# A change to a kernel

A Trainium2 kernel in raw Bass. Each change is traced through the code before it is run; then its result is given, and at the end why.

## The inputs

From the reference program:

~~~python
kernel_name = 'mk_cond_resid_d2_seqx_r4_60f772'
~~~

The reference program's inputs, by name, type and shape:

~~~text
x: float32 [4, 512, 512]
cond_2048: float32 [4, 512]
L0_cond_W_emb: float32 [512, 1024]
L0_cond_b_emb: float32 [1024]
L0_cond_g_norm: float32 [512]
L0_cond_W_qkv: float32 [512, 1536]
L0_cond_g_q: float32 [32]
L0_cond_g_k: float32 [32]
L0_cond_W_out: float32 [512, 512]
L1_cond_W_ih: float32 [512, 1536]
L1_cond_W_hh: float32 [512, 1536]
L1_cond_b_ih: float32 [1536]
L1_cond_b_hh: float32 [1536]
~~~

## The kernel

This version passes the check below. Parts that the changes do not touch are left out, as marked.

~~~python
from contextlib import ExitStack
import concourse.bass as bass
from concourse import mybir
ALU = mybir.AluOpType
ACT = mybir.ActivationFunctionType
F32 = mybir.dt.float32
F32R = mybir.dt.float32r
AX_X = mybir.AxisListType.X
P = 128
B, T, D = 4, 512, 512
HEADS = 16
DH = D // HEADS
KT = D // P
TT = T // P
G = HEADS // 4
EPS = 1e-6
BLK = P // B
QD = 32
N_TILES = G * TT
N_QUADS = G * TT
LAG = 6
N_SLOTS = N_QUADS + LAG + 1
N_BLK = T // BLK
RING = 44
HIST = 16
ENTRY = 3 * 17
GCOL = 3 * P
LEAD = 12
WAVE = BLK // 2
ADD = 8
def attention_gru_kernel(nc, x, cond, W_emb, b_emb, g_norm, W_qkv, g_q, g_k, W_out,
                         W_ih, W_hh, b_ih, b_hh, out):
    with ExitStack() as ctx:
        def sb(name, shape):
            return ctx.enter_context(nc.sbuf_tensor(name, shape, F32))
        def sem(name):
            return ctx.enter_context(nc.semaphore(name))
# ... lines 38 to 41 left out
        ident_r = ctx.enter_context(nc.sbuf_tensor("ident_r", [P, P], F32R))
# ... lines 43 to 48 left out
        b_in = sb("b_in", [P, GCOL])
        b_hid = sb("b_hid", [P, GCOL])
# ... lines 51 to 72 left out
        out_rows = xb_flat[:, 0:D]
# ... lines 74 to 82 left out
        with ExitStack() as attention_only:
            stacks = attention_only.enter_context(nc.sbuf_tensor("stacks", [P, 2, 2, 4, T], F32R))
            probs = attention_only.enter_context(nc.sbuf_tensor("probs", [P, 4, T], F32))
            probsT = attention_only.enter_context(nc.sbuf_tensor("probsT", [P, 4, TT, P], F32))
            v_sb = attention_only.enter_context(nc.sbuf_tensor("v_sb", [P, G, TT, P], F32))
            xnT = attention_only.enter_context(nc.sbuf_tensor("xnT", [P, KT, T], F32))
            split = attention_only.enter_context(nc.sbuf_tensor("split", [P, 2, 4, 4, DH], F32R))
            sq = attention_only.enter_context(nc.sbuf_tensor("sq", [P, 2, 2 * P], F32))
            embT = sq[:, 0, :]
            wout = attention_only.enter_context(nc.sbuf_tensor("wout", [P, KT, D], F32))
        seeds = sb("seeds", [P, RING, GCOL])
        gi_image = sb("gi_image", [P, 2 * B, GCOL])
        gi_spill = nc.dram_tensor("gi_spill", (P, 2 * B, GCOL), F32, kind="Internal").ap()
        ps = ctx.enter_context(nc.psum_tensor("ps", [P, 8, 512], F32))
        SC, PO, PJ, PM = (0, 1, 2, 3), 4, (5, 6), 7
        pj = lambda n: SC[n] if n < 4 else PJ[n % 2]
        X_BANKS = (PO, PJ[0], PJ[1], PM)
        GI_BANKS, ROW_BANK = (6, 7), 7
        (ld_cond, ld_emb, ld_wqkv, ld_wout, ld_wih, ld_whh, ld_bias, ld_gi_early, ld_gi_late, ld_x, ld_g, st_gi, st_out) = (
            sem(n) for n in ("ld_cond", "ld_emb", "ld_wqkv", "ld_wout", "ld_wih", "ld_whh", "ld_bias", "ld_gi_early", "ld_gi_late",
                             "ld_x", "ld_g", "st_gi", "st_out"))
        s = {n: sem(n) for n in (
            "ident_zero", "ident_ready", "identr_ready", "emb_done", "bemb1", "gn_ready", "pm_zero", "embT_done", "mod_ready", "gk_ready",
            "ssq_done", "rstd_done", "modb_ready", "xr_ready", "xn_ps", "xnT_dve", "xnT_act", "x_ps",
            "xT_ready", "out_sent", "pool_waited",
            "proj_done", "sq_done", "ss_done", "recip_done", "half_ready", "norm_done", "high_done", "split_ready", "ms_done", "qkms_done", "qkrs_done", "qn_done", "tq_done", "tk_done", "qT_ready", "kT_ready",
            "s_done", "max_done", "exp_done", "pt_done", "ptev_dve", "ptev_act",
            "rexp_done", "rtr_done", "r_ready", "pv_done", "oT_ready", "ox_ready", "y_done", "x1_ready",
            "bias_ready", "image_clear", "seeds_clear", "hid_n_ready", "pairs_ready", "banks_open", "gi_done", "gi_evac", "seeded", "h_a", "h_b",
            "r_sum", "zna_sum", "znb_sum", "rT_ready", "znaT_ready", "znbT_ready", "tr_done", "r_ready_gru", "va_done", "vb_done",
            "tza_done", "tzb_done", "za_done", "zb_done", "na_done", "nb_done", "out_added", "rows_ps", "rows_ready")}
        def step_banks(step):
            first = 3 * (step % 2)
            return first, first + 1, first + 2
        def seed_parts(wave):
            first = wave * WAVE % RING
            count = min(WAVE, RING - first)
            done = wave % 2 * WAVE
            return [part for part in ((first, done, count), (0, done + count, WAVE - count)) if part[2] > 0]
        ld_gi = (ld_gi_early, ld_gi_late)
        def gi_landed(wave):
            return 16 * sum(4 * len(seed_parts(w)) for w in range(wave % 2, wave + 1, 2))
        def elements(step, half):
            first = step % HIST * ENTRY + 3 + 24 * half
            return hist_flat[:, first:first + 24]
        def next_elements(step, half):
            first = (step + 1) % HIST * ENTRY + 3 + 24 * half - 1
            return hist_flat[:, first:first + 24]
        block = ctx.enter_context(nc.Block())
        @block.sync
        def _(sp):
            nat = lambda w: w.rearrange("(k p) n -> p k n", p=P)
            sp.dma_start(xb[:], x[0].rearrange("(t p) f -> p t f", p=P)).then_inc(ld_x, 16)
            sp.dma_start(wemb, nat(W_emb)).then_inc(ld_emb, 16)
            sp.wait_ge(ld_emb, 16)
            sp.dma_start(wqkv[:], nat(W_qkv)).then_inc(ld_wqkv, 16)
            for b in range(B):
                sp.wait_ge(s["xT_ready"], (b * KT + KT))
                if b < B - 1:
                    sp.dma_start(xb[:], x[b + 1].rearrange("(t p) f -> p t f", p=P)).then_inc(ld_x, 16)
            def send_gi(n):
                sp.wait_ge(s["gi_evac"], 3 * B * (n + 1))
                if n > 0:
                    sp.wait_ge(ld_gi_early, gi_landed(2 * n - 2))
                    sp.wait_ge(ld_gi_late, gi_landed(2 * n - 1))
                sp.dma_start(gi_spill, gi_image[:]).then_inc(st_gi, 16)
                sp.wait_ge(st_gi, 16 * (n + 1))
                for wave in (2 * n, 2 * n + 1):
                    if n > 0:
                        sp.wait_ge(s["seeded"], (wave + 1) * WAVE - RING)
                    for first, done, count in seed_parts(wave):
                        for j in range(4):
                            sp.dma_start(seeds[QD * j:QD * j + 2 * B, first:first + count, :],
                                         gi_spill[QD * j + done:QD * j + done + count].rearrange("t r n -> r t n")
                                         ).then_inc(ld_gi[wave % 2], 16)
            def send_rows(m):
                sp.wait_ge(s["rows_ready"], KT * (m + 1))
                for b in range(B):
                    sp.dma_start(out[b, m * BLK:m * BLK + BLK, :], out_rows[BLK * b:BLK * b + BLK, :]).then_inc(st_out, 16)
            sp.wait_ge(s["seeds_clear"], 2)
            send_gi(0)
            for m in range(N_BLK):
                if m + 1 < N_BLK:
                    send_gi(m + 1)
                if m > 0:
                    send_rows(m - 1)
            send_rows(N_BLK - 1)
            sp.wait_ge(st_out, 16 * B * N_BLK)
        @block.gpsimd
        def _(pool):
            def await_on_pool(semaphore, value):
                pool.wait_ge(semaphore, value)
                pool.sem_inc(s["pool_waited"], 1)
            nc.gpsimd.memset(ident[:], 0.0).then_inc(s["ident_zero"], 1)
            pool.wait_ge(s["ident_zero"], 1)
            nc.gpsimd.affine_select(out=ident[:], in_=ident[:], compare_op=ALU.not_equal, fill=1.0, base=0,
                                    pattern=[[-1, P]], channel_multiplier=1).then_inc(s["ident_ready"], 1)
            nc.gpsimd.memset(half_neg[:], -0.5).then_inc(s["half_ready"], 1)
            def rms_of_rows(batch):
                await_on_pool(s["ssq_done"], (batch + 1))
                nc.gpsimd.tensor_scalar(ms[:], ssq[:], D * EPS, None, ALU.add).then_inc(s["ms_done"], 1)
                await_on_pool(s["ms_done"], (batch + 1))
                nc.gpsimd.tensor_tensor(rstd[:], ms[:], half_neg[:, 0:TT], ALU.pow).then_inc(s["rstd_done"], 1)
            await_on_pool(s["half_ready"], 1)
            rms_of_rows(0)
            pool.dma_start(wout[:], W_out.rearrange("(k p) n -> p k n", p=P)).then_inc(ld_wout, 16)
            pool.dma_start(wih[:], W_ih.rearrange("(k p) n -> p k n", p=P)).then_inc(ld_wih, 16)
            for j in range(4):
                quarter = slice(QD * j, QD * j + QD)
                for tile, source in ((b_in, b_ih), (b_hid, b_hh)):
                    pool.dma_start(tile[quarter, :].rearrange("p (n x) -> p n x", x=QD),
                                   source.rearrange("(n j x) -> j n x", j=4, x=QD)[j].partition_broadcast(QD)
                                   ).then_inc(ld_bias, 16)
            await_on_pool(s["gk_ready"], 1)
            for b in range(B):
                for n in range(N_TILES):
                    n1 = (b * N_TILES + (n + 1))
                    await_on_pool(s["ss_done"], n1)
                    nc.gpsimd.tensor_scalar(qk_ms[:, n % 2], qk_ss[:, n % 2], DH * EPS, None, ALU.add).then_inc(s["qkms_done"], 1)
                    await_on_pool(s["qkms_done"], n1)
                    nc.gpsimd.tensor_tensor(qk_rs[:, n % 2], qk_ms[:, n % 2], half_neg[:], ALU.pow).then_inc(s["qkrs_done"], 1)
                    await_on_pool(s["qkrs_done"], n1)
                    nc.gpsimd.tensor_tensor(norm_qk[:, n % 2].rearrange("p (h d) -> p h d", d=DH),
                                            g_row[:].rearrange("p a h d -> p (a h) d"),
                                            qk_rs[:, n % 2, :].unsqueeze(2).broadcast_to([P, 8, DH]), ALU.mult).then_inc(s["norm_done"], 1)
                if b < B - 1:
                    rms_of_rows(b + 1)
                await_on_pool(s["oT_ready"], (b * G + (G + 1)))
                await_on_pool(s["xT_ready"], (b * KT + KT))
                nc.gpsimd.tensor_tensor(xT[:].rearrange("p k t -> p (k t)"), xT[:].rearrange("p k t -> p (k t)"),
                                        oT[:].rearrange("p k t -> p (k t)"), ALU.add).then_inc(s["ox_ready"], 1)
            nc.gpsimd.memset(seeds[:, RING // 2:RING, :], 0.0).then_inc(s["seeds_clear"], 1)
            await_on_pool(s["proj_done"], B * N_TILES)
            pool.dma_start(whh[:], W_hh.rearrange("(k p) n -> p k n", p=P)).then_inc(ld_whh, 16)
        @block.tensor
        def _(pe):
            def transpose(dst, src):
                return nc.tensor.transpose(dst, src, ident[:])
            pe.wait_ge(ld_cond, 16 * (KT + 2))
            pe.wait_ge(ld_emb, 16)
            pe.wait_ge(s["pm_zero"], 1)
            for k in range(KT):
# ... lines 225 to 232 left out
            for b in range(B):
# ... lines 234 to 240 left out
                for c in range(KT):
                    for t in range(TT):
                        last = transpose(ps[:, X_BANKS[c], P * t:P * t + P], xb[:, t, P * c:P * c + P])
                    last.then_inc(s["x_ps"], 1)
                pe.wait_ge(ld_wqkv, 16)
                def transpose_stack(qk, i, bank):
                    for hh in range(4):
                        last = nc.tensor.transpose(ps[:, bank, P * hh:P * hh + P].bitcast(F32R),
                                                   split[:, qk, hh].rearrange("p c d -> p (c d)"), ident_r[:])
                    last.then_inc(s[("tq_done", "tk_done")[qk]], 1)
                for slot in range(N_SLOTS):
                    n, i, m = slot, slot - 2, slot - LAG
                    def transpose_rexp():
                        pe.wait_ge(s["rexp_done"], (b * N_QUADS + m))
                        transpose(ps[:, PJ[slot % 2], 3 * P:4 * P], rexp[:]).then_inc(s["rtr_done"], 1)
                    def project(k):
                        g, t = divmod(n, TT)
                        return nc.tensor.matmul(ps[:, pj(n), 0:3 * P], xnT[:, k, P * t:P * t + P],
                                                wqkv[:, k, :].rearrange("p (a g n) -> p a g n", a=3, g=G)[:, :, g, :],
                                                start=(k == 0), stop=(k == KT - 1))
                    def transpose_q():
                        pe.wait_ge(s["kT_ready"], (b * N_TILES + i))
                        pe.wait_ge(s["split_ready"], (b * N_TILES + (i + 1)))
                        transpose_stack(0, i, PM)
# ... lines 265 to 324 left out
                    if slot < LAG and 0 <= i:
# ... lines 326 to 331 left out
                        transpose_stack(1, i, PO)
                pe.wait_ge(ld_wout, 16)
                pe.wait_ge(s["oT_ready"], (b * G + (G + 1)))
                for c in range(KT):
# ... lines 336 to 338 left out
                    last.then_inc(s["y_done"], 1)
            pe.wait_ge(ld_wih, 16)
            pe.wait_ge(ld_whh, 16)
            def gi_piece(k, gates, b, block_no, bank):
                first, width = (0, 2 * P) if gates == GATES_RZ else (2 * P, P)
                for j in range(4):
                    last = nc.tensor.matmul(ps[QD * j:QD * j + QD, bank, first:first + width],
                                            x1T[:, k, b, BLK * block_no:BLK * block_no + BLK],
                                            gate_cols(wih[:, k, :], gates, j), start=(k == 0), stop=(k == KT - 1),
                                            tile_position=(0, QD * j))
                return last
            GATES_RZ, GATE_N = slice(0, 2), 2
            PIECES = [[(k, GATES_RZ)] for k in range(KT)] + [[(0, GATE_N), (1, GATE_N)], [(2, GATE_N), (3, GATE_N)]]
            def hidden_side(bank, gates, chunks, step, half):
                for k in (2 * half, 2 * half + 1):
                    first = step % HIST * ENTRY + 3 * (1 + B * k) + 1
                    for j in range(4):
                        weights = whh[:, k, :].rearrange("p (g c j x) -> p g c j x", c=KT, j=4, x=QD)[:, gates, chunks, j, :]
                        last = nc.tensor.matmul(ps[QD * j:QD * j + B, bank, 0:P],
                                                hist_flat[:, first:first + 3 * B - 2:3], weights,
                                                start=False, stop=False, skip_group_check=True, tile_position=(0, QD * j))
                return last
            R_GATE, ZN_GATES = 0, slice(1, 3)
            ALL_CHUNKS, CHUNKS_A, CHUNKS_B = slice(0, 4), slice(0, 2), slice(2, 4)
            pe.wait_ge(s["x1_ready"], (B + 1) * KT)
            for bank in range(6):
                for j in range(4):
                    last = nc.tensor.matmul(ps[QD * j:QD * j + B, bank, 0:P], ident[:, 0:B], ident[:],
                                            start=True, stop=True, tile_position=(0, QD * j))
            last.then_inc(s["banks_open"], 1)
            for n, b in ((0, 0), (0, 1), (0, 2), (0, 3), (1, 0), (1, 1)):
                if B * n + b >= 2:
                    pe.wait_ge(s["gi_evac"], 3 * (B * n + b - 1))
                for piece in PIECES:
                    for k, gates in piece:
                        last = gi_piece(k, gates, b, n, GI_BANKS[b % 2])
                last.then_inc(s["gi_done"], 1)
            def rows_of_block(m, c):
                for b in range(B):
                    last = nc.tensor.matmul(ps[BLK * b:BLK * b + BLK, ROW_BANK, P * c:P * c + P],
                                            x1T[:, c, b, BLK * m:BLK * m + BLK], ident[:], start=True, stop=True,
                                            tile_position=(0, BLK * b))
                return last
            for step in range(T):
                m, u = divmod(step, BLK)
                r_bank, zna_bank, znb_bank = step_banks(step)
                pe.wait_ge(s["h_a"], step + 1)
                pe.wait_ge(s["seeded"], step + 1)
                hidden_side(r_bank, R_GATE, ALL_CHUNKS, step, 0)
                hidden_side(zna_bank, ZN_GATES, CHUNKS_A, step, 0)
                pe.wait_ge(s["h_b"], step + 1)
                hidden_side(r_bank, R_GATE, ALL_CHUNKS, step, 1).then_inc(s["r_sum"], 1)
                hidden_side(zna_bank, ZN_GATES, CHUNKS_A, step, 1).then_inc(s["zna_sum"], 1)
                hidden_side(znb_bank, ZN_GATES, CHUNKS_B, step, 0)
                hidden_side(znb_bank, ZN_GATES, CHUNKS_B, step, 1).then_inc(s["znb_sum"], 1)
                ahead, q = divmod(step + LEAD, BLK)
                n = ahead + 1
                if n < N_BLK and q < 6 * B and step + LEAD >= 12:
                    b, i = divmod(q, 6)
                    if i == 0:
                        pe.wait_ge(s["gi_evac"], 3 * (B * n + b - 1))
                        if b == 1 and n >= 3:
                            pe.wait_ge(s["rows_ready"], KT * (n - 2))
                    for k, gates in PIECES[i]:
                        last = gi_piece(k, gates, b, n, GI_BANKS[b % 2])
                    if i == 5:
                        last.then_inc(s["gi_done"], 1)
                if m > 0 and 15 <= u < 15 + KT:
                    if u == 15:
                        pe.wait_ge(s["out_added"], BLK // ADD * m)
                        if m + 1 == N_BLK:
                            pe.wait_ge(s["rows_ready"], KT * (m - 1))
                        else:
                            pe.wait_ge(s["gi_evac"], 3 * B * (m + 2))
                    rows_of_block(m - 1, u - 15).then_inc(s["rows_ps"], 1)
            pe.wait_ge(s["out_added"], T // ADD)
            pe.wait_ge(s["rows_ready"], KT * (N_BLK - 1))
            for c in range(KT):
                rows_of_block(N_BLK - 1, c).then_inc(s["rows_ps"], 1)
        @block.scalar
        def _(act):
            for k in range(KT):
                act.dma_start(condT[:, k, :], cond[:, P * k:P * k + P].rearrange("b p -> p b"),
                             allow_slow_non_contiguous=True).then_inc(ld_cond, 16)
            act.dma_start(bembT[:], b_emb.rearrange("(k p) -> p k", p=P), allow_slow_non_contiguous=True).then_inc(ld_cond, 16)
            act.dma_start(gnT[:], g_norm.rearrange("(k p) -> p k", p=P), allow_slow_non_contiguous=True).then_inc(ld_cond, 16)
            for hh in range(4):
                act.dma_start(g_row[:, 0, hh, :], g_q.partition_broadcast(P)).then_inc(ld_g, 16)
                act.dma_start(g_row[:, 1, hh, :], g_k.partition_broadcast(P)).then_inc(ld_g, 16)
            def sum_squares():
                for t in range(TT):
                    last = nc.scalar.activation(xr[:, t, :], xb[:, t, :], ACT.Square, accum_out=ssq[:, t:t + 1])
                last.then_inc(s["ssq_done"], 1)
            act.wait_ge(ld_x, 16)
            sum_squares()
            act.wait_ge(ld_g, 128)
            nc.scalar.mul(g_row[:, 1], g_row[:, 1], DH ** 0.5).then_inc(s["gk_ready"], 1)
            for b in range(B):
# ... lines 437 to 441 left out
                for c in range(KT):
                    act.wait_ge(s["x_ps"], (b * KT + (c + 1)))
                    if c == 0:
                        act.wait_ge(s["x1_ready"], (b * KT + KT))
                    nc.scalar.activation(xT[:, c, :], ps[:, X_BANKS[c], :], ACT.Copy).then_inc(s["xT_ready"], 1)
                for slot in range(N_SLOTS):
                    j, i, m = slot - 1, slot - 2, slot - LAG
                    if 0 <= j < N_TILES:
# ... lines 450 to 454 left out
                        nc.scalar.activation(sq[:, j % 2, :], ps[:, pj(j), 0:2 * P], ACT.Square).then_inc(s["sq_done"], 1)
                    def evacuate_stack(qk, i, bank):
                        g, t = divmod(i, TT)
                        act.wait_ge(s[("tq_done", "tk_done")[qk]], (b * N_TILES + (i + 1)))
                        nc.scalar.activation(stacks[:, g % 2, qk, :, P * t:P * t + P],
                                             ps[:, bank, :].rearrange("p (h t) -> p h t", h=4),
                                             ACT.Copy).then_inc(s[("qT_ready", "kT_ready")[qk]], 1)
                    if 3 <= slot <= LAG:
                        evacuate_stack(0, slot - 3, PM)
# ... lines 464 to 466 left out
                    if 0 <= m - 1 < N_QUADS:
                        g, q = divmod(m - 1, TT)
                        act.wait_ge(s["rtr_done"], (b * N_QUADS + m))
                        nc.scalar.activation(rT_sb[:, g % 2, P * q:P * q + P], ps[:, PJ[slot % 2], 3 * P:4 * P],
                                             ACT.Copy).then_inc(s["r_ready"], 1)
                    if 0 <= m < N_QUADS:
                        for hh in range(4):
# ... lines 474 to 479 left out
                        for hh in (2, 3):
                            act.wait_ge(s["pt_done"], (b * (4 * N_QUADS) + (4 * m + hh + 1)))
                            nc.scalar.activation(probsT[:, hh, :, :].rearrange("p k q -> p (k q)"), ps[:, SC[hh], :],
                                                 ACT.Copy).then_inc(s["ptev_act"], 1)
                if b < B - 1:
                    act.wait_ge(ld_x, (b * 16 + 32))
                    sum_squares()
            def seed(step):
                nc.scalar.activation(ps[:, 3 * (step % 2):3 * (step % 2) + 3, 0:P],
                                     seeds[:, step % RING, :].rearrange("p (u n) -> p u n", u=3),
                                     ACT.Copy).then_inc(s["seeded"], 1)
            def copy_rows(c):
                nc.scalar.activation(out_rows[:, P * c:P * c + P], ps[:, ROW_BANK, P * c:P * c + P],
                                     ACT.Copy).then_inc(s["rows_ready"], 1)
            act.wait_ge(s["banks_open"], 1)
            act.wait_ge(s["pairs_ready"], 1)
            act.wait_ge(ld_gi_early, gi_landed(0))
            seed(0)
            seed(1)
            for step in range(T):
                m, u = divmod(step, BLK)
                act.wait_ge(s["rT_ready"], step + 1)
                nc.scalar.activation(r_pair[:, :, 1].rearrange("p (c b) -> p c b", b=B), rT[:].rearrange("p (c r) -> p c r", r=QD)[:, :, 0:B],
# ... lines 503 to 511 left out
                    act.wait_ge(s[v_name], step + 1)
                    nc.scalar.activation(elements(step, half).rearrange("p (e s) -> p e s", s=3)[:, :, 0:3:2],
                                         v_pair[:, 8 * half:8 * half + 8, 1].unsqueeze(2).broadcast_to([P, 8, 2]),
                                         ACT.Tanh).then_inc(s[n_name], 1)
                if step + 2 < T:
                    if (step + 2) % WAVE == 0:
                        act.wait_ge(ld_gi[(step + 2) // WAVE % 2], gi_landed((step + 2) // WAVE))
                    seed(step + 2)
                if m > 0 and 20 <= u < 20 + KT:
                    c = u - 20
                    if c == 0:
                        act.wait_ge(st_out, 16 * B * (m - 1))
                    act.wait_ge(s["rows_ps"], KT * (m - 1) + KT)
                    copy_rows(c)
            act.wait_ge(st_out, 16 * B * (N_BLK - 1))
            for c in range(KT):
                act.wait_ge(s["rows_ps"], KT * N_BLK)
                copy_rows(c)
        @block.vector
        def _(dve):
# ... lines 532 to 534 left out
            def over_rms(batch):
                dve.wait_ge(s["rstd_done"], (batch + 1))
                for t in range(TT):
                    nc.vector.tensor_scalar(xr[:, t, :], xb[:, t, :], rstd[:, t:t + 1], None, ALU.mult).then_inc(s["xr_ready"], 1)
            nc.vector.memset(ps[:, PM, :], 0.0).then_inc(s["pm_zero"], 1)
            dve.wait_ge(s["ident_ready"], 1)
            nc.vector.tensor_copy(ident_r[:], ident[:]).then_inc(s["identr_ready"], 1)
            dve.wait_ge(ld_cond, 16 * (KT + 2))
            nc.vector.tensor_scalar_add(bembT[:, 0:KT], bembT[:, 0:KT], 1.0).then_inc(s["bemb1"], 1)
            nc.vector.tensor_scalar_mul(gnT[:], gnT[:], D ** 0.5).then_inc(s["gn_ready"], 1)
# ... lines 545 to 557 left out
            for b in range(B):
# ... lines 559 to 581 left out
                for slot in range(N_SLOTS):
# ... lines 583 to 602 left out
                    if 0 <= m < N_QUADS:
# ... lines 604 to 606 left out
                        nc.vector.tensor_copy(rexp[:].rearrange("p (h d) -> p h d", d=DH),
                                              recip[:].unsqueeze(2).broadcast_to([P, 4, DH])).then_inc(s["rexp_done"], 1)
                    if 0 <= m - 1 < N_QUADS and (m - 1) % TT == TT - 1:
                        dve.wait_ge(s["pv_done"], (b * N_QUADS + m))
                        dve.wait_ge(s["r_ready"], (b * N_QUADS + m))
                        nc.vector.tensor_tensor(oT[:, (m - 1) // TT, :], ps[:, PO, :], rT_sb[:, (m - 1) // TT % 2, :], ALU.mult).then_inc(s["oT_ready"], 1)
                if b < B - 1:
                    over_rms(b + 1)
                else:
                    nc.vector.memset(seeds[:, 0:RING // 2, :], 0.0).then_inc(s["seeds_clear"], 1)
                dve.wait_ge(s["ox_ready"], (b + 1))
                for c in range(KT):
                    dve.wait_ge(s["y_done"], (b * KT + (c + 1)))
                    nc.vector.tensor_tensor(x1T[:, c, bass.ds(b, 1), :], ps[:, SC[c]:SC[c] + 1, :], xT[:, c:c + 1, :],
                                            ALU.add).then_inc(s["x1_ready"], 1)
            dve.wait_ge(ld_bias, 16 * 8)
            nc.vector.tensor_tensor(b_in[:, 0:2 * P], b_in[:, 0:2 * P], b_hid[:, 0:2 * P], ALU.add).then_inc(s["bias_ready"], 1)
            halves = lambda ap: ap.rearrange("p (h n) -> p h n", h=2)
            gate_of_row = lambda row, g: gi_image[:, row, P:3 * P].rearrange("p (h g n) -> p h g n", h=2, g=2)[:, :, g, :]
            nc.vector.memset(gi_image[:], 0.0).then_inc(s["image_clear"], 1)
            dve.wait_ge(s["image_clear"], 1)
            for b in range(B):
                nc.vector.tensor_copy(gate_of_row(b, 1), halves(b_hid[:, 2 * P:3 * P]))
            nc.vector.memset(r_pair[:], 0.0)
            nc.vector.memset(z_trip[:, :, 0], 0.0)
            nc.vector.memset(hist_flat, 0.0).then_inc(s["hid_n_ready"], 1)
            dve.wait_ge(s["hid_n_ready"], 1)
            nc.vector.tensor_copy(hist[:, 0, 1:17, 1], condT[:].rearrange("p k b -> p (k b)"))
            nc.vector.memset(z_trip[:, :, 1], -1.0).then_inc(s["pairs_ready"], 1)
            dve.wait_ge(s["pairs_ready"], 1)
            dve.sem_inc(s["h_a"], 1)
            dve.sem_inc(s["h_b"], 1)
            def evacuate_gi(b, part, bank):
                psum = ps[:, bank, P * part:P * part + P]
                bias = b_in[:, P * part:P * part + P]
                if part == 0:
                    op = nc.vector.tensor_tensor(gi_image[:, b, 0:P], psum, bias, ALU.add)
                else:
                    op = nc.vector.tensor_tensor(gate_of_row((b, B + b)[part - 1], part - 1), halves(psum), halves(bias), ALU.add)
                op.then_inc(s["gi_evac"], 1)
            def add_out(first):
                at = first % HIST
                entries = (at + 1) % HIST
                x1_part = x1T[:].rearrange("p c b t -> p (c b) t")[:, :, first:first + ADD]
                if entries + ADD <= HIST:
                    pieces = ((0, ADD, entries),)
                else:
                    pieces = ((0, HIST - entries, entries), (HIST - entries, ADD, 0))
                for lo, hi, entry in pieces:
                    h_part = hist[:, entry:entry + hi - lo, 1:17, 1].rearrange("p t e -> p e t")
                    last = nc.vector.tensor_tensor(x1_part[:, :, lo:hi], x1_part[:, :, lo:hi], h_part, ALU.add)
                last.then_inc(s["out_added"], 1)
            for n, b in ((0, 0), (0, 1), (0, 2), (0, 3), (1, 0)):
                dve.wait_ge(s["gi_done"], B * n + b + 1)
                if n == 1:
                    dve.wait_ge(st_gi, 16)
                for part in range(3):
                    evacuate_gi(b, part, GI_BANKS[b % 2])
            for step in range(T):
                m, u = divmod(step, BLK)
                r_bank, zna_bank, znb_bank = step_banks(step)
                def transpose_zn(half, bank):
                    return nc.vector.transpose(
                        znT[:, half, :].rearrange("p (r k b s) -> p k r s b", r=4, k=4, b=B, s=2), ps[:, bank, 0:P])
                def candidate(half):
                    first = 16 * half
                    return nc.vector.tensor_tensor_scan(
                        v_pair[:].rearrange("p e s -> p (e s)")[:, first:first + 16],
                        r_pair[:].rearrange("p e s -> p (e s)")[:, first:first + 16],
                        znT[:, half, 16:32], 0.0, ALU.mult, ALU.add)
                def z_gate(half):
                    return nc.vector.tensor_scalar(z_trip[:, 8 * half:8 * half + 8, 2], t_z[:, half, :], 0.5, 0.5,
                                                   ALU.mult, ALU.add)
                def new_state(half):
                    return nc.vector.tensor_tensor_scan(
                        next_elements(step, half), z_trip[:].rearrange("p e s -> p (e s)")[:, 24 * half:24 * half + 24],
                        elements(step, half), 0.0, ALU.mult, ALU.add)
                dve.wait_ge(s["r_sum"], step + 1)
                nc.vector.transpose(rT[:], ps[:, r_bank, 0:P]).then_inc(s["rT_ready"], 1)
                dve.wait_ge(s["zna_sum"], step + 1)
                transpose_zn(0, zna_bank).then_inc(s["znaT_ready"], 1)
                dve.wait_ge(s["r_ready_gru"], step + 1)
                dve.wait_ge(s["znaT_ready"], step + 1)
# ... lines 690 to 693 left out
                dve.wait_ge(s["za_done"], step + 1)
                new_state(0).then_inc(s["h_a"], 1)
                dve.wait_ge(s["znb_sum"], step + 1)
                transpose_zn(1, znb_bank).then_inc(s["znbT_ready"], 1)
                dve.wait_ge(s["znbT_ready"], step + 1)
                candidate(1).then_inc(s["vb_done"], 1)
                dve.wait_ge(s["tzb_done"], step + 1)
                z_gate(1).then_inc(s["zb_done"], 1)
                dve.wait_ge(s["nb_done"], step + 1)
                dve.wait_ge(s["zb_done"], step + 1)
                new_state(1).then_inc(s["h_b"], 1)
                ahead, q = divmod(step + LEAD - 6, BLK)
                b, part = divmod(q, 6)
                n = ahead + 1
                if n < N_BLK and b < B and part < 3 and step + LEAD - 6 >= 6:
                    if part == 0:
                        dve.wait_ge(s["gi_done"], B * n + b + 1)
                        if b == 0:
                            dve.wait_ge(st_gi, 16 * n)
                    evacuate_gi(b, part, GI_BANKS[b % 2])
                if step % ADD == 1 and step > ADD:
                    dve.wait_ge(s["h_a"], step)
                    dve.wait_ge(s["h_b"], step)
                    add_out(step - 1 - ADD)
            dve.wait_ge(s["h_a"], T + 1)
            dve.wait_ge(s["h_b"], T + 1)
            add_out(T - ADD)
_INS = ["x", "cond_2048", "L0_cond_W_emb", "L0_cond_b_emb", "L0_cond_g_norm", "L0_cond_W_qkv", "L0_cond_g_q",
        "L0_cond_g_k", "L0_cond_W_out", "L1_cond_W_ih", "L1_cond_W_hh", "L1_cond_b_ih", "L1_cond_b_hh"]
def kernel(**inputs):
# ... lines 724 to 729 left out
    for name in _INS:
        a = _np.ascontiguousarray(inputs[name])
        arrays[f"in_{name}"] = a
        args.append(nc.dram_tensor(f"in_{name}", a.shape, _mybir.dt.from_np(a.dtype), kind="ExternalInput").ap())
    args.append(nc.dram_tensor("out_0", (B, T, D), F32, kind="ExternalOutput").ap())
# ... lines 735 to 738 left out
~~~

## The check

Each version is built for the chip and then run in the instruction-level simulator with its race detector on. The run must end, and the outputs must be finite and agree with the reference within bounds. A version can fail by a data race, a semaphore race, a deadlock, NaN or inf, wrong values, a read of memory that it has not written, or a refusal by the build. The simulator fills memory that was never written with NaN and refuses most reads of bytes that still belong to an earlier tile.

## Change 1, to the kernel above

~~~diff
--- before.py
+++ after.py
@@ -21,12 +21,13 @@
 LAG = 6
 N_SLOTS = N_QUADS + LAG + 1
 N_BLK = T // BLK
-RING = 44
+RING = 36
 HIST = 16
 ENTRY = 3 * 17
 GCOL = 3 * P
 LEAD = 12
-WAVE = BLK // 2
+WAVE = 8
+FETCH_LEAD = 17
 ADD = 8
 def attention_gru_kernel(nc, x, cond, W_emb, b_emb, g_norm, W_qkv, g_q, g_k, W_out,
                          W_ih, W_hh, b_ih, b_hh, out):
@@ -91,15 +92,15 @@
             embT = sq[:, 0, :]
             wout = attention_only.enter_context(nc.sbuf_tensor("wout", [P, KT, D], F32))
         seeds = sb("seeds", [P, RING, GCOL])
-        gi_image = sb("gi_image", [P, 2 * B, GCOL])
-        gi_spill = nc.dram_tensor("gi_spill", (P, 2 * B, GCOL), F32, kind="Internal").ap()
+        gi_image = sb("gi_image", [P, B, GCOL])
+        gi_spill = nc.dram_tensor("gi_spill", (2, B, P, GCOL), F32, kind="Internal").ap()
         ps = ctx.enter_context(nc.psum_tensor("ps", [P, 8, 512], F32))
         SC, PO, PJ, PM = (0, 1, 2, 3), 4, (5, 6), 7
         pj = lambda n: SC[n] if n < 4 else PJ[n % 2]
         X_BANKS = (PO, PJ[0], PJ[1], PM)
         GI_BANKS, ROW_BANK = (6, 7), 7
-        (ld_cond, ld_emb, ld_wqkv, ld_wout, ld_wih, ld_whh, ld_bias, ld_gi_early, ld_gi_late, ld_x, ld_g, st_gi, st_out) = (
-            sem(n) for n in ("ld_cond", "ld_emb", "ld_wqkv", "ld_wout", "ld_wih", "ld_whh", "ld_bias", "ld_gi_early", "ld_gi_late",
+        (ld_cond, ld_emb, ld_wqkv, ld_wout, ld_wih, ld_whh, ld_bias, ld_gi0, ld_gi1, ld_gi2, ld_gi3, ld_x, ld_g, st_gi, st_out) = (
+            sem(n) for n in ("ld_cond", "ld_emb", "ld_wqkv", "ld_wout", "ld_wih", "ld_whh", "ld_bias", "ld_gi0", "ld_gi1", "ld_gi2", "ld_gi3",
                              "ld_x", "ld_g", "st_gi", "st_out"))
         s = {n: sem(n) for n in (
             "ident_zero", "ident_ready", "identr_ready", "emb_done", "bemb1", "gn_ready", "pm_zero", "embT_done", "mod_ready", "gk_ready",
@@ -108,20 +109,20 @@
             "proj_done", "sq_done", "ss_done", "recip_done", "half_ready", "norm_done", "high_done", "split_ready", "ms_done", "qkms_done", "qkrs_done", "qn_done", "tq_done", "tk_done", "qT_ready", "kT_ready",
             "s_done", "max_done", "exp_done", "pt_done", "ptev_dve", "ptev_act",
             "rexp_done", "rtr_done", "r_ready", "pv_done", "oT_ready", "ox_ready", "y_done", "x1_ready",
-            "bias_ready", "image_clear", "seeds_clear", "hid_n_ready", "pairs_ready", "banks_open", "gi_done", "gi_evac", "seeded", "h_a", "h_b",
+            "bias_ready", "seeds_clear", "hid_n_ready", "pairs_ready", "banks_open", "gi_done", "gi_evac", "seeded", "h_a", "h_b",
             "r_sum", "zna_sum", "znb_sum", "rT_ready", "znaT_ready", "znbT_ready", "tr_done", "r_ready_gru", "va_done", "vb_done",
             "tza_done", "tzb_done", "za_done", "zb_done", "na_done", "nb_done", "out_added", "rows_ps", "rows_ready")}
         def step_banks(step):
             first = 3 * (step % 2)
             return first, first + 1, first + 2
-        def seed_parts(wave):
-            first = wave * WAVE % RING
+        def seed_parts(block_no, wave):
+            first = (block_no * BLK + wave * WAVE) % RING
             count = min(WAVE, RING - first)
-            done = wave % 2 * WAVE
+            done = wave * WAVE
             return [part for part in ((first, done, count), (0, done + count, WAVE - count)) if part[2] > 0]
-        ld_gi = (ld_gi_early, ld_gi_late)
-        def gi_landed(wave):
-            return 16 * sum(4 * len(seed_parts(w)) for w in range(wave % 2, wave + 1, 2))
+        ld_gi = (ld_gi0, ld_gi1, ld_gi2, ld_gi3)
+        def gi_landed(block_no, wave):
+            return 16 * sum(2 * 4 * len(seed_parts(n, wave)) for n in range(block_no + 1))
         def elements(step, half):
             first = step % HIST * ENTRY + 3 + 24 * half
             return hist_flat[:, first:first + 24]
@@ -140,33 +141,46 @@
                 sp.wait_ge(s["xT_ready"], (b * KT + KT))
                 if b < B - 1:
                     sp.dma_start(xb[:], x[b + 1].rearrange("(t p) f -> p t f", p=P)).then_inc(ld_x, 16)
-            def send_gi(n):
-                sp.wait_ge(s["gi_evac"], 3 * B * (n + 1))
-                if n > 0:
-                    sp.wait_ge(ld_gi_early, gi_landed(2 * n - 2))
-                    sp.wait_ge(ld_gi_late, gi_landed(2 * n - 1))
-                sp.dma_start(gi_spill, gi_image[:]).then_inc(st_gi, 16)
-                sp.wait_ge(st_gi, 16 * (n + 1))
-                for wave in (2 * n, 2 * n + 1):
-                    if n > 0:
-                        sp.wait_ge(s["seeded"], (wave + 1) * WAVE - RING)
-                    for first, done, count in seed_parts(wave):
-                        for j in range(4):
-                            sp.dma_start(seeds[QD * j:QD * j + 2 * B, first:first + count, :],
-                                         gi_spill[QD * j + done:QD * j + done + count].rearrange("t r n -> r t n")
-                                         ).then_inc(ld_gi[wave % 2], 16)
-            def send_rows(m):
+            def spill(n, b):
+                sp.wait_ge(s["gi_evac"], B * n + b + 1)
+                if n >= 2 and b == 0:
+                    for wave in range(4):
+                        sp.wait_ge(ld_gi[wave], gi_landed(n - 2, wave))
+                sp.dma_start(gi_spill[n % 2, b], gi_image[:, b, :]).then_inc(st_gi, 16)
+            def fetch(n, wave, j):
+                for first, done, count in seed_parts(n, wave):
+                    rows = slice(QD * j + done, QD * j + done + count)
+                    sp.dma_start(seeds[QD * j:QD * j + B, first:first + count, 0:2 * P],
+                                 gi_spill[n % 2, :, rows, 0:2 * P]).then_inc(ld_gi[wave], 16)
+                    sp.dma_start(seeds[QD * j + B:QD * j + 2 * B, first:first + count, 2 * P:3 * P],
+                                 gi_spill[n % 2, :, rows, 2 * P:3 * P]).then_inc(ld_gi[wave], 16)
+            def send_rows(m, b):
                 sp.wait_ge(s["rows_ready"], KT * (m + 1))
-                for b in range(B):
-                    sp.dma_start(out[b, m * BLK:m * BLK + BLK, :], out_rows[BLK * b:BLK * b + BLK, :]).then_inc(st_out, 16)
+                sp.dma_start(out[b, m * BLK:m * BLK + BLK, :], out_rows[BLK * b:BLK * b + BLK, :]).then_inc(st_out, 16)
             sp.wait_ge(s["seeds_clear"], 2)
-            send_gi(0)
-            for m in range(N_BLK):
-                if m + 1 < N_BLK:
-                    send_gi(m + 1)
-                if m > 0:
-                    send_rows(m - 1)
-            send_rows(N_BLK - 1)
+            for b in range(B):
+                spill(0, b)
+            sp.wait_ge(st_gi, 16 * B)
+            for wave in range(4):
+                for j in range(4):
+                    fetch(0, wave, j)
+            spill(1, 0)
+            for step in range(T):
+                m, u = divmod(step, BLK)
+                n, due = divmod(step + FETCH_LEAD, BLK)
+                if 1 <= n < N_BLK and due < 16:
+                    wave, j = divmod(due, 4)
+                    if due == 0:
+                        sp.wait_ge(st_gi, 16 * B * (n + 1))
+                    sp.wait_ge(s["seeded"], step + 2)
+                    fetch(n, wave, j)
+                ahead, due = divmod(step + LEAD - 7, BLK)
+                if ahead + 1 < N_BLK and due % 6 == 0 and due < 6 * B and step + LEAD - 7 >= 6:
+                    spill(ahead + 1, due // 6)
+                if m > 0 and 24 <= u < 24 + B:
+                    send_rows(m - 1, u - 24)
+            for b in range(B):
+                send_rows(N_BLK - 1, b)
             sp.wait_ge(st_out, 16 * B * N_BLK)
         @block.gpsimd
         def _(pool):
@@ -211,7 +225,7 @@
                 await_on_pool(s["xT_ready"], (b * KT + KT))
                 nc.gpsimd.tensor_tensor(xT[:].rearrange("p k t -> p (k t)"), xT[:].rearrange("p k t -> p (k t)"),
                                         oT[:].rearrange("p k t -> p (k t)"), ALU.add).then_inc(s["ox_ready"], 1)
-            nc.gpsimd.memset(seeds[:, RING // 2:RING, :], 0.0).then_inc(s["seeds_clear"], 1)
+            nc.gpsimd.memset(seeds[:, RING // 2:RING, 0:2 * P], 0.0).then_inc(s["seeds_clear"], 1)
             await_on_pool(s["proj_done"], B * N_TILES)
             pool.dma_start(whh[:], W_hh.rearrange("(k p) n -> p k n", p=P)).then_inc(ld_whh, 16)
         @block.tensor
@@ -368,7 +382,7 @@
             last.then_inc(s["banks_open"], 1)
             for n, b in ((0, 0), (0, 1), (0, 2), (0, 3), (1, 0), (1, 1)):
                 if B * n + b >= 2:
-                    pe.wait_ge(s["gi_evac"], 3 * (B * n + b - 1))
+                    pe.wait_ge(s["gi_evac"], B * n + b - 1)
                 for piece in PIECES:
                     for k, gates in piece:
                         last = gi_piece(k, gates, b, n, GI_BANKS[b % 2])
@@ -396,7 +410,7 @@
                 if n < N_BLK and q < 6 * B and step + LEAD >= 12:
                     b, i = divmod(q, 6)
                     if i == 0:
-                        pe.wait_ge(s["gi_evac"], 3 * (B * n + b - 1))
+                        pe.wait_ge(s["gi_evac"], B * n + b - 1)
                         if b == 1 and n >= 3:
                             pe.wait_ge(s["rows_ready"], KT * (n - 2))
                     for k, gates in PIECES[i]:
@@ -409,7 +423,7 @@
                         if m + 1 == N_BLK:
                             pe.wait_ge(s["rows_ready"], KT * (m - 1))
                         else:
-                            pe.wait_ge(s["gi_evac"], 3 * B * (m + 2))
+                            pe.wait_ge(s["gi_evac"], B * (m + 2))
                     rows_of_block(m - 1, u - 15).then_inc(s["rows_ps"], 1)
             pe.wait_ge(s["out_added"], T // ADD)
             pe.wait_ge(s["rows_ready"], KT * (N_BLK - 1))
@@ -485,15 +499,17 @@
                     act.wait_ge(ld_x, (b * 16 + 32))
                     sum_squares()
             def seed(step):
-                nc.scalar.activation(ps[:, 3 * (step % 2):3 * (step % 2) + 3, 0:P],
-                                     seeds[:, step % RING, :].rearrange("p (u n) -> p u n", u=3),
+                r_bank, zna_bank, znb_bank = step_banks(step)
+                nc.scalar.activation(ps[:, r_bank, 0:P], seeds[:, step % RING, 0:P], ACT.Copy)
+                nc.scalar.activation(ps[:, zna_bank:znb_bank + 1, 0:P].rearrange("p h (g n) -> p h g n", g=2),
+                                     seeds[:, step % RING, P:3 * P].rearrange("p (g h n) -> p h g n", g=2, h=2),
                                      ACT.Copy).then_inc(s["seeded"], 1)
             def copy_rows(c):
                 nc.scalar.activation(out_rows[:, P * c:P * c + P], ps[:, ROW_BANK, P * c:P * c + P],
                                      ACT.Copy).then_inc(s["rows_ready"], 1)
             act.wait_ge(s["banks_open"], 1)
             act.wait_ge(s["pairs_ready"], 1)
-            act.wait_ge(ld_gi_early, gi_landed(0))
+            act.wait_ge(ld_gi[0], gi_landed(0, 0))
             seed(0)
             seed(1)
             for step in range(T):
@@ -515,7 +531,8 @@
                                          ACT.Tanh).then_inc(s[n_name], 1)
                 if step + 2 < T:
                     if (step + 2) % WAVE == 0:
-                        act.wait_ge(ld_gi[(step + 2) // WAVE % 2], gi_landed((step + 2) // WAVE))
+                        wave = (step + 2) // WAVE % 4
+                        act.wait_ge(ld_gi[wave], gi_landed((step + 2) // BLK, wave))
                     seed(step + 2)
                 if m > 0 and 20 <= u < 20 + KT:
                     c = u - 20
@@ -613,7 +630,11 @@
                 if b < B - 1:
                     over_rms(b + 1)
                 else:
-                    nc.vector.memset(seeds[:, 0:RING // 2, :], 0.0).then_inc(s["seeds_clear"], 1)
+                    nc.vector.memset(seeds[:, 0:RING // 2, 0:2 * P], 0.0)
+                    dve.wait_ge(ld_bias, 16 * 8)
+                    nc.vector.tensor_copy(seeds[:, :, 2 * P:3 * P],
+                                          b_hid[:, 2 * P:3 * P].unsqueeze(1).broadcast_to([P, RING, P])
+                                          ).then_inc(s["seeds_clear"], 1)
                 dve.wait_ge(s["ox_ready"], (b + 1))
                 for c in range(KT):
                     dve.wait_ge(s["y_done"], (b * KT + (c + 1)))
@@ -621,12 +642,6 @@
                                             ALU.add).then_inc(s["x1_ready"], 1)
             dve.wait_ge(ld_bias, 16 * 8)
             nc.vector.tensor_tensor(b_in[:, 0:2 * P], b_in[:, 0:2 * P], b_hid[:, 0:2 * P], ALU.add).then_inc(s["bias_ready"], 1)
-            halves = lambda ap: ap.rearrange("p (h n) -> p h n", h=2)
-            gate_of_row = lambda row, g: gi_image[:, row, P:3 * P].rearrange("p (h g n) -> p h g n", h=2, g=2)[:, :, g, :]
-            nc.vector.memset(gi_image[:], 0.0).then_inc(s["image_clear"], 1)
-            dve.wait_ge(s["image_clear"], 1)
-            for b in range(B):
-                nc.vector.tensor_copy(gate_of_row(b, 1), halves(b_hid[:, 2 * P:3 * P]))
             nc.vector.memset(r_pair[:], 0.0)
             nc.vector.memset(z_trip[:, :, 0], 0.0)
             nc.vector.memset(hist_flat, 0.0).then_inc(s["hid_n_ready"], 1)
@@ -636,14 +651,12 @@
             dve.wait_ge(s["pairs_ready"], 1)
             dve.sem_inc(s["h_a"], 1)
             dve.sem_inc(s["h_b"], 1)
-            def evacuate_gi(b, part, bank):
-                psum = ps[:, bank, P * part:P * part + P]
-                bias = b_in[:, P * part:P * part + P]
-                if part == 0:
-                    op = nc.vector.tensor_tensor(gi_image[:, b, 0:P], psum, bias, ALU.add)
-                else:
-                    op = nc.vector.tensor_tensor(gate_of_row((b, B + b)[part - 1], part - 1), halves(psum), halves(bias), ALU.add)
-                op.then_inc(s["gi_evac"], 1)
+            def evacuate_gi(n, b):
+                dve.wait_ge(s["gi_done"], B * n + b + 1)
+                if n > 0 and b == 0:
+                    dve.wait_ge(st_gi, 16 * B * n)
+                nc.vector.tensor_tensor(gi_image[:, b, :], ps[:, GI_BANKS[b % 2], 0:GCOL], b_in[:],
+                                        ALU.add).then_inc(s["gi_evac"], 1)
             def add_out(first):
                 at = first % HIST
                 entries = (at + 1) % HIST
@@ -656,12 +669,9 @@
                     h_part = hist[:, entry:entry + hi - lo, 1:17, 1].rearrange("p t e -> p e t")
                     last = nc.vector.tensor_tensor(x1_part[:, :, lo:hi], x1_part[:, :, lo:hi], h_part, ALU.add)
                 last.then_inc(s["out_added"], 1)
+            dve.wait_ge(s["bias_ready"], 1)
             for n, b in ((0, 0), (0, 1), (0, 2), (0, 3), (1, 0)):
-                dve.wait_ge(s["gi_done"], B * n + b + 1)
-                if n == 1:
-                    dve.wait_ge(st_gi, 16)
-                for part in range(3):
-                    evacuate_gi(b, part, GI_BANKS[b % 2])
+                evacuate_gi(n, b)
             for step in range(T):
                 m, u = divmod(step, BLK)
                 r_bank, zna_bank, znb_bank = step_banks(step)
@@ -702,15 +712,9 @@
                 dve.wait_ge(s["nb_done"], step + 1)
                 dve.wait_ge(s["zb_done"], step + 1)
                 new_state(1).then_inc(s["h_b"], 1)
-                ahead, q = divmod(step + LEAD - 6, BLK)
-                b, part = divmod(q, 6)
-                n = ahead + 1
-                if n < N_BLK and b < B and part < 3 and step + LEAD - 6 >= 6:
-                    if part == 0:
-                        dve.wait_ge(s["gi_done"], B * n + b + 1)
-                        if b == 0:
-                            dve.wait_ge(st_gi, 16 * n)
-                    evacuate_gi(b, part, GI_BANKS[b % 2])
+                ahead, due = divmod(step + LEAD - 6, BLK)
+                if ahead + 1 < N_BLK and due % 6 == 0 and due < 6 * B and step + LEAD - 6 >= 6:
+                    evacuate_gi(ahead + 1, due // 6)
                 if step % ADD == 1 and step > ADD:
                     dve.wait_ge(s["h_a"], step)
                     dve.wait_ge(s["h_b"], step)
~~~

### Trace

1. The diff in order.
   - Constants: RING 44→36, WAVE 16→8, new FETCH_LEAD 17.
   - `gi_image` becomes [P, 4, 384]; `gi_spill` becomes (2, 4, P, 384); `ld_gi0..3` replace two semaphores; `image_clear` goes.
   - `seed_parts` and `gi_landed` take a block and a wave.
   - SP: `spill`, `fetch`, `send_rows(m, b)` and a loop over steps.
   - GpSimd clears only columns 0:256 of seed rows 18..35.
   - PE: `gi_evac` thresholds lose the factor 3.
   - ACT: `seed` becomes two activations; `ld_gi` waits are per wave.
   - DVE: clears rows 0..17, copies the n bias into all 36 rows, drops the image clearing, and evacuates one 384-column piece per (n, b).

2. Layout. GI PSUM puts gate r at 0:128, z at 128:256, n at 256:384, partition 32j+t. `evacuate_gi` adds `b_in[:]`, whose first 256 columns also hold `b_hid`; `dve.wait_ge(s["bias_ready"], 1)` orders that. Fetch places r,z in partitions 32j+b and n in 32j+4+b. Row b's n columns keep the copied `b_hid`, and rows 4+b keep zero in 0:256. These are the contents the old image built. Rows 8..31 now carry a finite bias in n, but `candidate` takes `znT[:, half, 16:32]`, the r=0 group, which comes from rows 0..7 only. Values hold.

3. Is the permuted seed right and legal? Source P:3P is read as (g, h, n) = (2, 2, 64) and emitted h, g, n; the destination banks zna and zna+1 hold (g n) = 128 columns. `hidden_side` writes gates 1:3 by two chunks of 32, the same order. Operands are fp32 with three free dims. The first activation has no increment, but ScalarE is strict FIFO per the Trainium skill's TensorE page, so `seeded` on the second covers both. The removed single write and the two new ones both follow the ACT waits on `va_done` and `vb_done`, which follow the DVE transposes of those banks (the first wait's loop is partly left out; `act.wait_ge(s[v_name], step + 1)` is printed). No bank conflict arises.

4. Aliased SBUF: `seeds` is allocated after `attention_only` closes. Assuming consecutive placement, stacks cover 0..32768, probs ..40960, probsT ..49152, v_sb ..57344, xnT ..65536. New seeds take 0..55296 and gi_image 55296..61440. GpSimd now clears from 27648, inside stacks. Could PE still read them? The last `oT_ready` follows `pv_done`, which follows the score matmuls on PE, and the memset comes after `await_on_pool(s["oT_ready"], ...)`. DVE now touches probsT and v_sb through the n columns; it has itself waited for the last `pv_done`. gi_image overlays v_sb and xnT only after `gi_done`. DVE and GpSimd clears are disjoint in columns or rows. Closed.

5. Initialisation. Rows 0..17 and 18..35 get zero in 0:256, and all 36 get bias in 256:384, after `dve.wait_ge(ld_bias, 16 * 8)`. Eight pool DMAs give 128, issued before the pool's long loop, so this wait cannot cycle. `seeds_clear` reaches 2. gi_image is filled by each evacuation before its spill, so the removed memset leaves no unwritten byte.

6. `st_gi`. Four initial spills reach 64 before fetch(0); spill(1,0) follows. In the loop, step 1 gives due 6: spill(1,1); step 7: (1,2); step 13: (1,3). Step 15 gives n=1, due 0 and waits 128, the total of all spills issued. Spill(2,0) comes at step 27. For n=15, spill (15,3) is at step 461, the wait for 1024 at 463. DVE's wait 16·4·n before evac(n,0) is also exact, because spill(n,0) needs `gi_evac` 4n+1. That protects all four image rows.

7. `ld_gi`: can spill(2,0)'s wait at step 27 be met by fetch(1) increments? By then fetch(1, 0..2) and fetch(1,3,0) are in flight. But fetch(1,0,0) at step 15 waits seeded 17, so ACT has seeded 16 and passed waves 0, 1 and 2 of block 0. Fetch(1,3,0) waits seeded 29, past seed 24 and its wave 3 wait. Each wave's old total therefore stands before a new increment on it is issued. The ACT waits are exact likewise. Counts: 2 DMAs × 4 quarters × parts × 16, matching `fetch`; block 1 wave 0 starts at slot 32, count 4, two parts, so its total is 128+256 = 384.

8. Ring reuse. Fetch(n, w, j) is at step 32n+4w+j−17 and waits seeded ≥ 32n+4w+j−15. The slots' old rows need 32n+8w−28. The tightest is w=3, j=0: 32n−3 against 32n−4. It holds by one. DRAM half n%2 is rewritten only after block n−2's four waves landed, by the wait in step 7.

9. `gi_evac` and banks. PE needs (n, b−2) gone: count 4n+b−1, as coded. At step 0, (1,2) needs 5: the four plus the pre-loop (1,0). Rows at u=15 need 4(m+2); evac(m+1,3) is done at DVE u=12. Bank 7 is thus free before rows, and `rows_ready` still guards (n,1) afterwards. The last block's bank was already checked at m=14 with 64.

10. Deadlock. DVE evac(1,1) at step 0 precedes SP spill(1,1) at step 1. Fetch(n,0) goes at 32n−17, while ACT needs it in iteration 32n−2. Fetch(n,3,3) at 32n−2 wants seeded 32n, and needs nothing of wave 3. Rows are made at PE u=15..18, copied at ACT u=20..23, sent at SP u=24..27; the ACT wait on `st_out` concerns blocks already sent. Final sends follow the loop. No cycle appears.

11. No fault stands. The riskiest access is the fetch into the 36-slot ring, with margin one at w=3; `sp.wait_ge(s["seeded"], step + 2)` closes it, and also orders the reused `ld_gi` increments. The left-out lines remain a small doubt. The forecast is that the version passes.

Verdict before the run: it passes the check (chance of passing: 87 in 100).

### Result

The version passed the check. It also gave the right result on a Trainium2 chip.

## Why change 1 passed

A near version failed with a semaphore race:

~~~text
SemaphoreRace: DVE (I-45614) waits for semaphore $113 st_gi >= 16, which can be met by SP (I-65) (incremented it to 16) and also by SP (I-71) (incremented it to 64): on hardware the wait may pass after either.
~~~

From that version to this one:

~~~diff
--- before.py
+++ after.py
@@ -654,6 +654,6 @@
             def evacuate_gi(n, b):
                 dve.wait_ge(s["gi_done"], B * n + b + 1)
-                if n > 0:
-                    dve.wait_ge(st_gi, 16 * (B * (n - 1) + b + 1))
+                if n > 0 and b == 0:
+                    dve.wait_ge(st_gi, 16 * B * n)
                 nc.vector.tensor_tensor(gi_image[:, b, :], ps[:, GI_BANKS[b % 2], 0:GCOL], b_in[:],
                                         ALU.add).then_inc(s["gi_evac"], 1)
~~~

The most delicate place is the reuse of `gi_image` while its spills share one semaphore, `st_gi`. SP issues the four block 0 spills with no wait on `st_gi` between them. Only the total 64 shows that all have landed. The Trainium skill's DMA page gives the rule: when DMAs in flight share a semaphore, an early total can be filled by later DMAs' increments.

The near version waited for `16 * (B * (n - 1) + b + 1)`, which is 16 at n=1, b=0. The message says just this: `st_gi >= 16` can be met by I-65 (to 16) and by I-71 (to 64). I-65 is likely the first spill and I-71 the fourth. DVE could then overwrite row 0 while its spill was still reading it.

This version waits `dve.wait_ge(st_gi, 16 * B * n)` only at b == 0. That is the full total of every spill that can have been issued: `spill(n, 0)` first waits for `gi_evac` at 4n+1, an increment that comes from the evacuation behind this very wait. DVE then goes through b = 1 to 3 with all four rows of block n-1 already landed. SP's own waits, 16·B and then `16 * B * (n + 1)`, are totals too: 64, then 128 at step 15 and 1024 at step 463.

The trace in hindsight. The forecast was right. Step 6 decided it: it tied the exact total 64n to `spill(n, 0)` needing `gi_evac` 4n+1; the near version did not wait for that total at b = 0. Step 11 ranked the ring fetch as riskier; its margin recounts as 32n-3 against 32n-4.



Step 4 rested on an assumed consecutive placement, and step 3 partly on left-out lines around the ACT waits. Step 3 also took "strict FIFO" as covering the first seed write's completion. The race detector accepted that order, and the chip gave the right result, without proving the order in general. The simulator run bears out step 10 on deadlock and step 5 on unwritten bytes, as far as the checker sees.

To carry over. When several DMAs in flight share one semaphore, check for each wait that every increment it does not count is ordered after that wait or after the increments it counts, and find the line that gives that order.
